# A change to a kernel

A Trainium2 kernel in raw Bass. Each change is traced through the code before it is run; then its result is given, and at the end why.

## The inputs

From the reference program:

~~~python
kernel_name = 'mk_gnn_ffn_d1_gnn_r8_32ab7c'
~~~

The reference program's inputs, by name, type and shape:

~~~text
x: float32 [12500, 256]
src: int32 [212500]
dst: int32 [212500]
L0_gnn_W_layer: float32 [256, 256]
L0_gnn_b_layer: float32 [256]
L0_gnn_w_a1: float32 [1, 256]
L0_gnn_b_a1: float32 [1]
L0_gnn_w_a2: float32 [1, 256]
L0_gnn_b_a2: float32 [1]
L0_ffn_W_gat: float32 [256, 16]
L0_ffn_att_src: float32 [4, 4]
L0_ffn_att_dst: float32 [4, 4]
L0_ffn_b_gat: float32 [16]
L0_ffn_ln_gamma: float32 [16]
L0_ffn_ln_beta: float32 [16]
L0_ffn_W1: float32 [4, 256, 512]
L0_ffn_b1: float32 [4, 512]
L0_ffn_W2: float32 [4, 512, 256]
L0_ffn_b2: float32 [4, 256]
L0_ffn_edge_index: int32 [2, 131072]
~~~

## The kernel

This version passes the check below. Parts that the changes do not touch are left out, as marked.

~~~python
from contextlib import ExitStack, contextmanager
import numpy as np
import concourse.bass as bass
from concourse import mybir
FP32 = mybir.dt.float32
I32 = mybir.dt.int32
BF16 = mybir.dt.bfloat16
ALU = mybir.AluOpType
ACT = mybir.ActivationFunctionType
AX = mybir.AxisListType
P = 128
NODES = 12500
D = 256
TILES = -(-NODES // P)
PADDED = TILES * P
LAST = NODES - (TILES - 1) * P
# ... lines 17 to 20 left out
HE = HEADS * EXPERTS
# ... lines 22 to 27 left out
GW_IN = 24
ROW = D + 1
U = 16
class Graph:
    def __init__(self, edges, step_unit):
# ... lines 33 to 35 left out
        self.steps = U * -(-(self.tiles + TILES - 1) // U)
        self.jj = -(-(self.cols + TILES) // P)
        self.q = self.jj * P
GNN = Graph(212500, U)
CHUNKS = -(-GNN.steps // P)
LAST_STEPS = GNN.steps - (CHUNKS - 1) * P
CHUNK_ASKS, CHUNK_DONE = 10, 62
EXP_FIRST, EXP_EVERY, EXP_MEANWHILE = 36, 7, 11
GATE = Graph(131072, U)
class Tally:
# ... lines 46 to 48 left out
    def add(self, ins, k=1):
        ins.then_inc(self.sem, k)
# ... lines 51 to 59 left out
def loop(eng, count, *tallies):
    starts, made = [t.n for t, _ in tallies], [t.made for t, _ in tallies]
    with eng.Fori(0, count) as i:
# ... lines 63 to 84 left out
def program(nc, a, out, consts):
    ctx = ExitStack()
    with ctx:
# ... lines 88 to 94 left out
        stash = dram("stash", (GNN.steps // 8, P, 8, D))
        x1_rows = dram("x1_rows", (PADDED, D))
        xT_tiles = dram("xT_tiles", (TILES, P, 2 * P))
        gate_table = dram("gate_table", (PADDED, GW_IN))
        y_rows = dram("y_rows", (PADDED, EXPERTS * D))
        gate_blocks = dram("gate_blocks", (P, GATE.jj), I32)
        gate_blocks_f = dram("gate_blocks_f", (1, GATE.q))
        last_steps = dram("last_steps", (TILES, 1), I32)
        R1 = sb("R1", [P, GATE.q * GW_IN])
        WK = sb("WK", [P, 17552])
        FK = sb("FK", [P, GATE.q])
        FI = sb("FI", [P, GATE.q])
        S, E, A = WK[:, 0:4112], WK[:, 4112:11792], WK[:, 11792:17552]
        sort_bufs = [S[:, 0:W], S[:, W:2 * W]]
        spare = E[:, 0:1024]
        XR = R1[:, 0:TILES * D].rearrange("p (t d) -> p t d", d=D)
        ACC = R1[:, 0:TILES * 257].rearrange("p (t d) -> p t d", d=257)
        G = R1[:, :].rearrange("p (q w) -> p q w", w=GW_IN)
        KS = A[:, 0:GNN.q]
        GI, SC = A[:, GNN.q:2 * GNN.q], A[:, 2 * GNN.q:3 * GNN.q]
        ident, iota_row = sb("ident", [P, P]), sb("iota_row", [P, P])
        signs, part_id = sb("signs", [P, 8]), sb("part_id", [P, 1])
        stat = sb("stat", [P, TILES, 2])
        rstd, shift = sb("rstd", [P, TILES]), sb("shift", [P, TILES])
        eps = sb("eps", [P, 1])
        att, att_prod = sb("att", [P, 2, HE]), sb("att_prod", [P, 2, HE])
        gate_w = sb("gate_w", [P, 2, GW_IN])
        idx_slots = sb("idx_slots", [P, U], I32)
        waited = sb("waited", [P, 1 + 2 * GNN.steps // U])
        ones_row = sb("ones_row", [1, P])
        state = sb("state", [1, 4])
        joined, factor = sb("joined", [1, 2]), sb("factor", [P, 4])
        joined_block = sb("joined_block", [1, 1], I32)
        step_blocks = sb("step_blocks", [1, P], I32)
        col, row, carry = sb("col", [P, 2]), sb("row", [1, 2 * P]), sb("carry", [1, P + 1])
        ccol = sb("ccol", [P, 1])
        ps = ctx.enter_context(nc.psum_tensor("ps", [P, 8 * 512], FP32))
        nb = A[:, GNN.q:]
        xn = [nb[:, s * 256:(s + 1) * 256] for s in range(2)]
        xT = [nb[:, 512 + s * 256:768 + s * 256] for s in range(2)]
        lin = [nb[:, 1024 + s * 258:1024 + (s + 1) * 258] for s in range(2)]
# ... lines 136 to 139 left out
        proj = nb[:, 2400:2916].rearrange("p (k n) -> p k n", k=2)
        bias_row = nb[0:1, 2916:3174]
        bn = E[:, 1024:1024 + 6 * TILES].rearrange("p (t s) -> p t s", s=6)
        psT = [ps[:, 2048 + s * 512:2048 + s * 512 + 256] for s in range(2)]
        psL = [ps[:, 3072 + s * 512:3072 + s * 512 + 258] for s in range(2)]
# ... lines 145 to 150 left out
        xn_ready, xn_turned, xT_ready = sem("xn_ready"), sem("xn_turned"), sem("xT_ready")
        lin_ready, lin_copied = sem("lin_ready"), sem("lin_copied")
        rows_out = [sem(f"rows_out{s}") for s in range(2)]
# ... lines 154 to 157 left out
        landed = [sem(f"landed{s}") for s in range(U)]
        rows_kept = sem("rows_kept")
        blocks_ready = sem("blocks_ready")
# ... lines 161 to 172 left out
        y_ready, y_copied = sem("y_ready"), sem("y_copied")
        y_out = [sem(f"y_out{s}") for s in range(2)]
        exp_ready, exp_done = sem("exp_ready"), sem("exp_done")
        agg_ready, agg_done = sem("agg_ready"), sem("agg_done")
        messages_ready, high_ready, rest_ready = sem("messages_ready"), sem("high_ready"), sem("rest_ready")
        middle_ready, low_ready = sem("middle_ready"), sem("low_ready")
        gate_in, gates_need = sem("gate_in"), sem("gates_need")
        fin_in = [sem(f"fin_in{s}") for s in range(4)]
        fin_ready = sem("fin_ready")
        fin_out = [sem(f"fin_out{s}") for s in range(4)]
        block = ctx.enter_context(nc.Block())
        NP2 = TILES // 2
        GATE_KEPT = 2 * GATE.steps // U
        GNN_HOTS = GNN.steps
        f_scan = [WK[:, i * GATE.q:(i + 1) * GATE.q] for i in range(13)]
        R1_FREE = TILES * 257
        first_rows = R1[:, R1_FREE:R1_FREE + U * ROW].rearrange("p (s w) -> p s w", w=ROW)
        gbuf = [v.rearrange("p (s w) -> p s w", w=257) for v in
                (S[:, 0:U * 257], E[:, 2048:2048 + U * 257])]
        hot = E[:, 0:U * P].rearrange("p (s n) -> p s n", n=P)
# ... lines 193 to 199 stand in the diff
        SEVENS = TILES // SEVEN
        norm7 = [S[:, s * 2048:s * 2048 + SEVEN * D] for s in range(2)]
        xT7 = [A[:, s * 2048:s * 2048 + SEVEN * D] for s in range(2)]
        table7 = [E[:, s * 512:s * 512 + SEVEN * GW_IN] for s in range(2)]
        ps7 = [ps[:, 2048 + s * 512:2048 + s * 512 + SEVEN * GW_IN] for s in range(2)]
        w1 = WK[:, 0:4096].rearrange("p (k f) -> p k f", k=2)
        w2 = WK[:, 4096:8192].rearrange("p (c d) -> p c d", d=D)
        hidT = WK[:, 8192:10240].rearrange("p (s f n) -> p s f n", s=2, f=4)
        xe = WK[:, 10240:11264].rearrange("p (s t k n) -> p s t k n", s=2, t=2, k=2)
# ... lines 209 to 215 stand in the diff
        rest = WK[:, 17120:17440].rearrange("p (h s w) -> p h s w", h=2, w=20)
        def tiles_of(first, n):
            return WK[:, first:first + TILES * n].rearrange("p (t n) -> p t n", n=n)
        sums, agg, squares = tiles_of(6400, 20), tiles_of(8400, HE), tiles_of(10000, HE)
        den, scores, gates, beaten = (tiles_of(11600 + 400 * i, 4) for i in range(4))
        mu, var = WK[:, 13200:13200 + TILES], WK[:, 13300:13300 + TILES]
        gat_bias, gamma, beta = (WK[:, 13400 + HE * i:13400 + HE * (i + 1)] for i in range(3))
        yin = R1[:, 0:4096].rearrange("p (s n) -> p s n", s=4)
        x1in, mixed = (R1[:, 4096 + 1024 * i:5120 + 1024 * i].rearrange("p (s n) -> p s n", s=4) for i in range(2))
        GROUPS = TILES // 2
        @block.sync
        def _(sp):
            for dst_, src_ in ((ident, consts["ident"]), (iota_row, consts["iota_row"]),
                               (signs, consts["signs"]), (part_id, consts["part_id"])):
                sp.dma_start(dst_[:, :], src_).then_inc(consts_in, 16)
            sp.wait_ge(filled, 4)
            def load_keys(rows, cols, parts):
                n = rows.shape[0] // parts
                r, c = (sort_bufs[i].bitcast(I32) for i in range(2))
                sp.dma_start(r[0:parts, 0:n], rows.rearrange("(p c) -> p c", p=parts)).then_inc(keys_in, 16)
# ... lines 236 to 238 left out
            x_tiles = a["x"][0:(TILES - 1) * P, :].rearrange("(t p) d -> p t d", p=P)
            for c in range(7):
                n = 14 if c < 6 else 13
                sp.dma_start(XR[:, 14 * c:14 * c + n, :], x_tiles[:, 14 * c:14 * c + n, :]).then_inc(x_in[c], 16)
            sp.dma_start(XR[0:LAST, TILES - 1, :], a["x"][(TILES - 1) * P:, :]).then_inc(x_in[6], 16)
# ... lines 244 to 249 left out
            sp.dma_start(bias_row[0:1, 0:D], a["b_layer"].rearrange("(o n) -> o n", o=1)).then_inc(w_in, 16)
            for i, name in enumerate(("b_a2", "b_a1")):
                sp.dma_start(ba[:, i:i + 1], a[name].rearrange("(o n) -> o n", o=1)).then_inc(w_in, 16)
            def rows(table, width, base, pair):
                for s in range(2):
                    sp.wait_ge(lin_copied, base + pair * 2 + s + 1)
                    sp.dma_start(table[bass.ds((pair * 2 + s) * P, P), :], lin[s][:, 0:width]).then_inc(rows_out[s], 16)
                    if table is h_table:
                        sp.dma_start(table[bass.ds((pair * 2 + s) * P + PADDED, P), :],
                                     lin[s][:, 1:1 + width]).then_inc(rows_out[s], 16)
            with sp.Fori(0, NP2) as i:
# ... lines 261 to 264 left out
            for w, name in enumerate(("att_src", "att_dst")):
                sp.dma_start(att[:, w, :], a[name].rearrange("h e -> (h e)").partition_broadcast(P)).then_inc(gate_w_in, 16)
# ... lines 267 to 273 left out
            with sp.Fori(1, GNN.steps // 32) as i:
# ... lines 275 to 277 left out
            sp.wait_ge(summed, GNN.steps)
            for s in range(2):
                sp.dma_start(xin[s], x_tiles[:, 7 * s:7 * s + 7, :]).then_inc(xg_in[s], 16)
            with sp.Fori(0, 5) as i:
# ... lines 282 to 288 left out
            sp.dma_start(xin[1][0:LAST, 6, :], a["x"][(TILES - 1) * P:, :]).then_inc(xg_last, 16)
# ... lines 290 to 294 left out
            with sp.Fori(0, SEVENS // 2) as i:
# ... lines 296 to 313 left out
            sp.dma_start(b2_all.rearrange("p e d -> p (e d)"),
                         a["b2"].rearrange("e d -> (e d)").partition_broadcast(P)).then_inc(weights_in, 16)
            def load_xe(g, s):
                sp.dma_start(xe[:, s].rearrange("p t k n -> p t (k n)"),
                             xT_tiles[bass.ds(g * 2, 2), :, :].rearrange("t p n -> p t n")).then_inc(xe_in[s], 16)
            def store_y(g, s):
                sp.dma_start(y_rows[bass.ds(g * 2 * P, 2 * P), :].rearrange("(t p) n -> p t n", p=P),
                             ystage[:, s].rearrange("p t e d -> p t (e d)")).then_inc(y_out[s], 16)
            load_xe(0, 0)
            load_xe(1, 1)
            def next_group(g, s, load):
                sp.wait_ge(y_copied, (g + 1) * EXPERTS)
                store_y(g, s)
                if load:
                    load_xe(g + 2, s)
            with sp.Fori(0, GROUPS // 2 - 1) as i:
                for s in range(2):
                    next_group(i * 2 + s, s, True)
            next_group(GROUPS - 3, 0, True)
            next_group(GROUPS - 2, 1, False)
            next_group(GROUPS - 1, 0, False)
            sp.wait_ge(blocks_ready, 1)
            sp.dma_start(gate_blocks, f_scan[11][:, 0:GATE.jj].bitcast(I32)).then_inc(gate_in, 16)
            sp.wait_ge(gate_in, 16)
            sp.dma_start(f_scan[12][0:1, :].bitcast(I32), gate_blocks.rearrange("p (o j) -> o (p j)", o=1)).then_inc(gate_in, 16)
# ... lines 339 to 354 stand in the diff
            def load_mix(t, s):
                sp.dma_start(yin[:, s, :], y_rows[bass.ds(t * P, P), :]).then_inc(fin_in[s], 16)
                sp.dma_start(x1in[:, s, :], x1_rows[bass.ds(t * P, P), :]).then_inc(fin_in[s], 16)
            for s in range(4):
                load_mix(s, s)
            with sp.Fori(0, 23) as i:
                for s in range(4):
                    sp.wait_ge(fin_out[s], 16 * (i + 1))
                    load_mix(4 * i + 4 + s, s)
            for s in range(2):
                sp.wait_ge(fin_out[s], 16 * 24)
                load_mix(96 + s, s)
        @block.gpsimd
        def _(pool):
            r, c = (sort_bufs[i].bitcast(I32) for i in range(2))
            pool.memset(waited[:, :], 0.0)
            pool.memset(r, PAD_ROW).then_inc(filled, 1)
            pool.memset(c, 0).then_inc(filled, 1)
            pool.memset(XR[:, TILES - 1, :], 0.0).then_inc(filled, 2)
            staged = Tally(idx_staged, 2 + 2 * GNN.steps // U)
            def hold(n):
                pool.tensor_tensor(waited[:, bass.ds(n, 1)] if not isinstance(n, int) else waited[:, n:n + 1], waited[:, 0:1], waited[:, 0:1], ALU.add)
            kept = Tally(rows_kept)
# ... lines 378 to 382 left out
            def gather_resident(g, table, idx, slot, dest):
                turns = g.steps // U
                base = slots_used[0]
                def keep(i, h):
# ... lines 387 to 389 left out
                def stage(i, h):
                    pool.wait_ge(idx_staged, staged.add(pool.tensor_copy(
                        idx_slots[:, 8 * h:8 * h + 8], idx[:, bass.ds(i * U + 8 * h, 8)])))
# ... lines 393 to 397 left out
                with loop(pool, turns - 1, (staged, 2), (kept, 2)) as i:
                    for h in range(2):
                        pool.wait_ge(rows_kept, keep(i, h))
                        stage(i + 1, h)
                for h in range(2):
                    keep(turns - 1, h)
                slots_used[0] += turns
            for s in range(2):
                pool.wait_ge(rows_out[s], 32 * NP2)
            def first_half(i, h, first):
                pool.wait_ge(idx_staged, 2 * i + h + 1)
                if not first:
# ... lines 410 to 416 left out
            with pool.Fori(1, GNN.steps // U) as i:
                for h in range(2):
                    first_half(i, h, False)
            slots_used[0] += GNN.steps // U
# ... lines 421 to 423 left out
            pool.wait_ge(norm_ready, TILES)
            pool.memset(R1[:, GATE.steps * GW_IN:], 0.0)
            gather_resident(GATE, gate_table, FI.bitcast(I32),
                            lambda h: gate_slots[:, 8 * h:8 * h + 8, :],
                            lambda i, h: G[:, bass.ds(i * U + 8 * h, 8), :])
            def rest_of(i, h):
                pool.wait_ge(high_ready, 2 * i + h + 1)
                pool.tensor_tensor(rest[:, h], G[:, bass.ds(i * U + 8 * h, 8), 0:20], parts[:, h, :, 0, :],
# ... lines 432 to 434 left out
                pool.tensor_tensor(parts[:, h, :, 2, :], rest[:, h], parts[:, h, :, 1, :],
                                   ALU.subtract).then_inc(low_ready, 1)
            rest_of(0, 0)
            with pool.Fori(0, GATE.steps // U) as i:
                low(i, 0)
                rest_of(i, 1)
                low(i, 1)
                rest_of(i + 1, 0)
        @block.scalar
        def _(act):
            act.wait_ge(stat_ready, 1)
            act.activation(rstd[:, :], stat[:, :, 1], ACT.Sqrt, bias=eps[:, :]).then_inc(std_ready, 1)
            for k in range(4):
                act.wait_ge(prep_turned, 4)
                act.copy(proj[:, k % 2, (k // 2) * P:(k // 2 + 1) * P], ps[:, 2048 + k * P:2048 + (k + 1) * P]).then_inc(prep_copied, 1)
            act.wait_ge(prep_turned, 5)
            for kd in range(2):
                act.copy(proj[:, kd, D:D + 2], ps[:, 2560 + 2 * kd:2562 + 2 * kd]).then_inc(prep_copied, 1)
            act.copy(bias_row[0:1, D:D + 2], ps[0:1, 3072:3074]).then_inc(prep_copied, 1)
            act.wait_ge(std_ready, 2)
# ... lines 455 to 481 stand in the diff
            def gathered(i):
                for h in range(2):
                    for s in range(8 * h, 8 * h + 8):
                        act.wait_ge(landed[s], (i + 1) * 16)
                    act.dma_start(stash[bass.ds(2 * i + h, 1)].rearrange("o p s d -> p (o s) d"),
                                  first_rows[:, 8 * h:8 * h + 8, 0:D]).then_inc(stashed[h], 16)
                    act.copy(SC[:, bass.ds(i * U + 8 * h, 8)],
                             first_rows[:, 8 * h:8 * h + 8, D]).then_inc(a_kept, 1)
                    stage(i + 1, h)
            def chunk_exps(c):
                act.wait_ge(exp_ready, c + 1)
                act.activation(c_scan[11], c_scan[11], ACT.Exp)
                act.activation(joined[0:1, 0:1], joined[0:1, 0:1], ACT.Exp).then_inc(exp_done, 1)
            for h in range(2):
                stage(0, h)
            with act.Fori(0, EXP_FIRST) as i:
                gathered(i)
            with act.Fori(0, EXP_MEANWHILE) as c:
                chunk_exps(c)
                with act.Fori(0, EXP_EVERY) as i:
                    gathered(c * EXP_EVERY + EXP_FIRST + i)
            with act.Fori(EXP_FIRST + EXP_MEANWHILE * EXP_EVERY, GNN.steps // U) as i:
                gathered(i)
            with act.Fori(EXP_MEANWHILE, CHUNKS) as c:
# ... lines 506 to 509 left out
            def normalise_seven(g, s, first):
                if not first:
                    act.wait_ge(norm_turned, 4 * g - 4)
                for z in range(SEVEN):
                    normalise(norm7[s][:, z * D:(z + 1) * D], ACC, g * SEVEN + z).then_inc(norm_ready, 1)
            def keep_table(g, s, i):
                act.wait_ge(table_summed, g + 1)
                if i is not None:
                    act.wait_ge(table_out[s], i * 16)
                act.copy(table7[s], ps7[s]).then_inc(table_ready, 1)
# ... lines 520 to 525 left out
            with act.Fori(1, SEVENS // 2 - 1) as i:
# ... lines 527 to 533 left out
            def gelu(n, e, first):
                if not first:
# ... lines 536 to 542 left out
            with act.Fori(1, GROUPS) as g:
                for e in range(EXPERTS):
                    gelu(g * EXPERTS + e, e, False)
            for hd in range(HEADS):
                act.wait_ge(exp_ready, CHUNKS + 1 + hd)
                act.activation(f_scan[10], f_scan[9], ACT.Exp).then_inc(exp_done, 1)
            act.wait_ge(messages_ready, 1)
            def high(i, h, first=False):
                if not first:
                    act.wait_ge(agg_ready, 2 * i + h - 1)
                act.copy(parts[:, h, :, 0, :], G[:, bass.ds(i * U + 8 * h, 8), 0:20]).then_inc(high_ready, 1)
            def middle(i, h):
                act.wait_ge(rest_ready, 2 * i + h + 1)
                act.copy(parts[:, h, :, 1, :], rest[:, h]).then_inc(middle_ready, 1)
# ... lines 557 to 561 left out
            with act.Fori(1, GATE.steps // U) as i:
# ... lines 563 to 570 left out
            def store(t, s, rows=P):
                act.wait_ge(fin_ready, t + 1)
                o = out[bass.ds(t * P, P), :] if rows == P else out[(TILES - 1) * P:, :]
                act.dma_start(o, mixed[0:rows, s, :]).then_inc(fin_out[s], 16)
            with act.Fori(0, 24) as i:
# ... lines 576 to 582 left out
        def _(dve):
            done, ask = Tally(dve_done), Tally(to_turn)
            def link(ins, tally=None):
                tally = tally or done
                dve.wait_ge(tally.sem, tally.add(ins))
# ... lines 588 to 591 left out
            dve.memset(ones_row[:, :], 1.0).then_inc(dve_done, 1)
            done.local = 2
            dve.wait_ge(consts_in, 64)
            for c in range(7):
                dve.wait_ge(x_in[c], 16 if c < 6 else 32)
                with loop(dve, 2, (done, 7)) as i:
                    for s in range(7):
                        t = 14 * c + 7 * i + s
                        done.add(dve.bn_stats(bn[:, bass.ds(t, 1), :].rearrange("p o s -> p (o s)"),
                                              XR[:, bass.ds(t, 1), :].rearrange("p o d -> p (o d)")))
# ... lines 602 to 616 left out
            dve.engine_nop().then_inc(stat_ready, 1)
# ... lines 618 to 620 left out
            dve.tensor_add(bias_row[0:1, D:D + 2], bias_row[0:1, D:D + 2], ba).then_inc(proj_ready, 1)
            def sort(g):
                cur = [0]
                n = g.edges // (HEADER_PARTS if g is GNN else P)
                parts = HEADER_PARTS if g is GNN else P
                r, c = (sort_bufs[i].bitcast(I32) for i in range(2))
# ... lines 627 to 677 left out
            def spread(g, keys):
# ... lines 679 to 682 left out
                bufs = [E[:, i * g.q:(i + 1) * g.q].bitcast(I32) for i in range(4)]
                cu, at = keys.bitcast(I32), -1
                for bit in range(6, -1, -1):
# ... lines 686 to 692 left out
                    o = new if bit else keys.bitcast(I32)
# ... lines 694 to 701 left out
            def gather_index(g, keys, dest, scratch, last):
                k_int = keys.bitcast(I32)
                e0, e1, e2 = (scratch[:, i * g.q:(i + 1) * g.q].bitcast(I32) for i in range(3))
                link(dve.tensor_scalar(e0, k_int, LOW, None, ALU.bitwise_and))
                link(dve.tensor_scalar(e1, k_int, 14, LOW, ALU.logical_shift_right, ALU.bitwise_and))
                link(dve.tensor_scalar(e2, e0, 0, None, ALU.is_equal))
                link(dve.tensor_scalar(e1, e1, 1 + PADDED if g is GNN else 1, None, ALU.add))
                link(dve.tensor_tensor(e1, e1, e2, ALU.mult))
                link(dve.tensor_tensor(e0, e0, e1, ALU.add))
                last(dve.tensor_scalar(dest.bitcast(I32), e0, -1, 0, ALU.add, ALU.max))
            for s in range(2):
                dve.wait_ge(rows_out[s], 32 * NP2)
            gather_index(GNN, KS, GI, E, lambda ins: ins.then_inc(idx_ready, 1))
            link(dve.memset(SC[:, GNN.steps:], 0.0))
            r, c = (sort_bufs[i].bitcast(I32) for i in range(2))
# ... lines 717 to 720 left out
            sort(GATE)
            spread(GATE, FK[:, :])
            gather_index(GATE, FK[:, :], FI[:, :], E, link)
            dve.wait_ge(gate_w_in, 48)
            for w in range(2):
                link(dve.tensor_tensor(att_prod[:, :, :], gate_w[:, :, 0:HE], att[:, w:w + 1, :].broadcast_to([P, 2, HE]), ALU.mult))
                link(dve.tensor_reduce(gate_w[:, :, HE + 4 * w:HE + 4 * w + 4],
                                       att_prod[:, :, :].rearrange("p k (h e) -> p k h e", e=EXPERTS), AX.X, ALU.add))
            dve.engine_nop().then_inc(gate_w_ready, 1)
# ... lines 730 to 732 left out
            def seg_scan(res, d0, d1, op0, op1, neutral, reverse=False, state=None):
# ... lines 734 to 736 left out
                link(dve.tensor_reduce(col[:, 1:2], d0, AX.X, ALU.min))
# ... lines 738 to 741 left out
                if state is None:
# ... lines 743 to 746 left out
                link(dve.tensor_tensor_scan(v(o), v(row[:, P:2 * P]), v(row[:, 0:P]),
                                            neutral if state is None else state, op0, op1), ask)
                if state is not None:
                    link(dve.tensor_copy(state, carry[0:1, P:P + 1]))
                answer()
                link(dve.tensor_copy(ccol[:, :], ps[:, 0:1]))
                link(dve.tensor_tensor_scan(v(res), v(d0), v(d1), ccol[:, :], op0, op1))
# ... lines 754 to 762 left out
            def block_of_steps(g, keys_f, dest, tmp):
                link(dve.tensor_reduce(tmp[:, 0:g.jj], keys_f.rearrange("p (j n) -> p j n", n=P), AX.X, ALU.max))
                link(dve.tensor_scalar(tmp[:, 0:g.jj].bitcast(I32), tmp[:, 0:g.jj].bitcast(I32), 21, 127,
                                       ALU.logical_shift_right, ALU.bitwise_and))
                dve.tensor_scalar(dest[:, 0:g.jj].bitcast(I32), tmp[:, 0:g.jj].bitcast(I32), TILES - 1, None,
                                  ALU.min).then_inc(blocks_ready, 1)
            def marks_of(g, kf, tmp, head, edge, reset, nhead, reset_next):
                link(dve.tensor_scalar(tmp.bitcast(I32), kf.bitcast(I32), TAG | LOW, None, ALU.bitwise_and))
                link(dve.tensor_scalar(head, tmp, TAG_FLOAT, None, ALU.is_equal))
                link(dve.tensor_scalar(edge, tmp, TAG_FLOAT, None, ALU.is_gt if g is GNN else ALU.is_ge))
# ... lines 773 to 802 left out
            dve.engine_nop().then_inc(ones_set, 1)
            done.add(dve.memset(R1[:, 0:TILES * 257], 0.0))
# ... lines 805 to 809 left out
            def chunk_weights(c, kept):
# ... lines 811 to 813 left out
                link(dve.tensor_scalar(T1.bitcast(I32), c_keys.bitcast(I32), 14, 127,
                                       ALU.logical_shift_right, ALU.bitwise_and))
                link(dve.tensor_copy(c_rows, T1.bitcast(I32)))
                last_key = state[0:1, 3:4]
                link(dve.tensor_scalar(joined_block[:, :], last_key.bitcast(I32), 14, 127,
                                       ALU.logical_shift_right, ALU.bitwise_and))
                link(dve.tensor_copy(joined[0:1, 1:2], joined_block[:, :]))
                link(dve.tensor_scalar(joined_block[:, :], last_key.bitcast(I32), 21, 127,
# ... lines 822 to 825 left out
                link(dve.tensor_scalar(T1.bitcast(I32), KF.bitcast(I32), TAG | LOW, None, ALU.bitwise_and))
                done.add(dve.tensor_scalar(HD, T1, TAG_FLOAT, None, ALU.is_equal))
                done.add(dve.tensor_scalar(ED, T1, TAG_FLOAT, None, ALU.is_gt))
                link(dve.tensor_reduce(col[:, 0:1], KF, AX.X, ALU.max))
# ... lines 830 to 837 left out
                link(dve.tensor_scalar(step_blocks[:, :], row[0:1, 0:P].bitcast(I32), 21, 127,
                                       ALU.logical_shift_right, ALU.bitwise_and))
                link(dve.tensor_reduce(row[0:1, P:P + 1], row[0:1, 0:P], AX.X, ALU.max))
                link(dve.tensor_tensor(last_key, last_key, row[0:1, P:P + 1], ALU.max))
                link(dve.tensor_scalar(step_blocks[:, :], step_blocks[:, :], TILES - 1, None, ALU.min))
# ... lines 843 to 848 left out
                link(dve.tensor_tensor(factor[:, 2:3], part_id[:, :], factor[:, 1:2], ALU.is_equal))
# ... lines 850 to 852 left out
                _, (b,) = nc.values_load_multi_w_load_instructions(
                    joined_block[0:1, 0:1], engines=[mybir.EngineType.DVE], min_val=0, max_val=TILES - 1)
# ... lines 855 to 857 left out
            def one_hot(i, s):
                hots.add(dve.tensor_scalar(hot[:, s, :], iota_row[:, :], c_rows[:, bass.ds(i * U + s, 1)],
                                           c_weights[:, bass.ds(i * U + s, 1)], ALU.is_equal, ALU.mult))
            def add_turn(c, i, more):
                _, blocks = nc.values_load_multi_w_load_instructions(
                    step_blocks[0:1, bass.ds(i * U, U)],
                    engines=[mybir.EngineType.DVE], min_val=0, max_val=TILES - 1,
                    skip_runtime_bounds_check_because="the blocks are masked and clamped to 0..TILES - 1")
                for h in range(2):
                    for s in range(8):
                        b = blocks[8 * h + s]
                        dve.wait_ge(summed, c * P + i * U + 8 * h + s + 1)
# ... lines 870 to 875 left out
            def chunk(c, turns, kept):
# ... lines 877 to 879 left out
                with loop(dve, turns - 1, (hots, U), (adds, U)) as i:
                    add_turn(c, i, True)
                add_turn(c, turns - 1, False)
            with loop(dve, CHUNKS - 1, (done, CHUNK_DONE), (ask, CHUNK_ASKS), (back, CHUNK_ASKS), (hots, P), (adds, P)) as c:
                chunk(c, P // U, (c + 1) * 2 * P // U)
            chunk(CHUNKS - 1, LAST_STEPS // U, 2 * GNN.steps // U)
            rden = E[:, 3970:3970 + TILES]
# ... lines 887 to 907 left out
            dve.engine_nop().then_inc(stat_ready, 1)
            scales(3)
            def keep_turned(g, s, i):
                if i is not None:
# ... lines 912 to 918 left out
                keep_turned(s, s, None)
            with dve.Fori(1, SEVENS // 2) as i:
                for s in range(2):
                    keep_turned(2 * i + s, s, i)
            dve.wait_ge(weights_in, 16 * 5)
            ys = Tally(y_copied)
            def y_copy(n, e, s):
                dve.wait_ge(y_ready, n + 1)
                ys.add(dve.tensor_tensor(ystage[:, s, :, e, :],
                                         ps[:, 2048 + e * 512:2560 + e * 512].rearrange("p (t d) -> p t d", t=2),
                                         b2_all[:, e:e + 1, :].broadcast_to([P, 2, D]), ALU.add))
            for g in range(2):
                for e in range(EXPERTS):
                    y_copy(g * EXPERTS + e, e, g)
            with loop(dve, GROUPS // 2 - 1, (ys, 8)) as i:
                for s in range(2):
                    dve.wait_ge(y_out[s], 16 * (i + 1))
                    for e in range(EXPERTS):
                        y_copy((2 * i + 2 + s) * EXPERTS + e, e, s)
            dve.wait_ge(y_out[0], 16 * (GROUPS // 2))
# ... lines 939 to 960 stand in the diff
                link(dve.engine_nop(), ask)
                to_scan(GATE, fVD)
                attention(0.2, fH, fE, fRS, fNH, fRN, fVD, fVS, fVD, fV2, fMF, fMB, fT1, fX, CHUNKS + 1 + hd)
                answer()
                link(dve.tensor_copy(G[:, :, HE + hd].rearrange("p (k j) -> p j k", j=GATE.jj),
                                     ps[:, 0:GATE.q].rearrange("p (j k) -> p j k", k=P)),
                     ask if hd < HEADS - 1 else None)
            for hd in range(HEADS):
# ... lines 969 to 983 stand in the diff
                rows = FK[:, bass.ds(i * U + 8 * h, 8)].rearrange("p (s o) -> p s o", o=1)
                hots2.add(dve.tensor_tensor(plain_hot[:, 8 * h:8 * h + 8, :], iota_row[:, :].rearrange("p (o n) -> p o n", o=1)
                                            .broadcast_to([P, 8, P]), rows.broadcast_to([P, 8, P]), ALU.is_equal))
            def keep_sums(i, h):
                dve.wait_ge(agg_ready, 2 * i + h + 1)
                dve.tensor_reduce(G[:, bass.ds(i * U + 8 * h, 8), 0:20],
                                  ps[:, h * 512:h * 512 + 480].rearrange("p (s k w) -> p s w k", k=3, w=20),
                                  AX.X, ALU.add).then_inc(agg_done, 1)
            dve.engine_nop().then_inc(agg_done, 2)
            plain_hots(0, 0)
            plain_hots(0, 1)
            turns = GATE.steps // U
            with loop(dve, turns - 1, (hots2, 2)) as i:
                for h in range(2):
                    keep_sums(i, h)
                    plain_hots(i + 1, h)
            for h in range(2):
                keep_sums(turns - 1, h)
            dve.wait_ge(agg_done, 2 * turns + 2)
            for w in range(20):
                ch = G[:, 0:GATE.steps, w]
                link(dve.tensor_tensor_scan(ch, keep[:, 0:GATE.steps], ch, 0.0, ALU.mult, ALU.add))
            dve.wait_ge(gate_in, 96)
            with loop(dve, TILES // 7, (done, 7)) as i:
                _, lasts = nc.values_load_multi_w_load_instructions(
                    last_row[0:1, bass.ds(i * 7, 7)], engines=[mybir.EngineType.DVE],
                    min_val=0, max_val=GATE.steps - 1)
                for s in range(7):
                    done.add(dve.tensor_copy(sums[:, bass.ds((i * 7 + s), 1), :].rearrange("p o w -> p (o w)"),
                                             R1[:, bass.ds(lasts[s] * GW_IN, 20)]))
            dve.wait_ge(dve_done, done.n)
            dve.wait_ge(gates_need, 48)
            link(dve.tensor_scalar(den, sums[:, :, HE:HE + 4], 1e-16, None, ALU.add))
            link(dve.reciprocal(den, den))
            for hd in range(HEADS):
                link(dve.tensor_tensor(agg[:, :, hd * 4:hd * 4 + 4], sums[:, :, hd * 4:hd * 4 + 4],
                                       den[:, :, hd:hd + 1].broadcast_to([P, TILES, 4]), ALU.mult))
            def per_score(v):
                return v.rearrange("p (o n) -> p o n", o=1).broadcast_to([P, TILES, HE])
            link(dve.tensor_tensor(agg, agg, per_score(gat_bias), ALU.add))
            link(dve.tensor_reduce(mu, agg, AX.X, ALU.add))
            link(dve.tensor_scalar(mu, mu, 1.0 / HE, None, ALU.mult))
            mu3 = mu.rearrange("p (t o) -> p t o", o=1).broadcast_to([P, TILES, HE])
            link(dve.tensor_tensor(agg, agg, mu3, ALU.subtract))
            link(dve.tensor_tensor(squares, agg, agg, ALU.mult))
            link(dve.tensor_reduce(var, squares, AX.X, ALU.add))
# ... lines 1030 to 1033 left out
            link(dve.tensor_tensor(agg, agg, per_score(gamma), ALU.mult))
            link(dve.tensor_tensor(agg, agg, per_score(beta), ALU.add))
            link(dve.tensor_reduce(scores, agg.rearrange("p t (h e) -> p t e h", e=EXPERTS), AX.X, ALU.add))
# ... lines 1037 to 1044 left out
            link(dve.tensor_reduce(mu, scores, AX.X, ALU.max))
            mu4 = mu.rearrange("p (t o) -> p t o", o=1).broadcast_to([P, TILES, EXPERTS])
# ... lines 1047 to 1050 left out
            link(dve.tensor_reduce(mu, beaten, AX.X, ALU.add))
            link(dve.reciprocal(mu, mu))
            link(dve.tensor_tensor(gates, beaten, mu4, ALU.mult))
            dve.engine_nop().then_inc(blocks_ready, 1)
# ... lines 1055 to 1066 left out
                for s in range(4):
                    mix(4 * i + s, s, i + 1)
            for s in range(2):
                mix(96 + s, s, 25)
        @block.tensor
        def _(pe):
            asked = Tally(to_turn)
            def asked_for():
                pe.wait_ge(to_turn, asked.pass_by())
            pe.wait_ge(consts_in, 64)
            pe.wait_ge(w_in, 16 * 7)
            pe.wait_ge(dve_done, 2)
            for k in range(4):
                kd, kn = k % 2, k // 2
                pe.transpose(ps[:, 2048 + k * P:2048 + (k + 1) * P], w_nat[:, kn, kd * P:(kd + 1) * P],
                             ident[:, :]).then_inc(prep_turned, 1)
            for kd in range(2):
                for kn in range(2):
                    pe.matmul(ps[:, 2560 + 2 * kd:2562 + 2 * kd], w_nat[:, kn, kd * P:(kd + 1) * P], wa[:, kn, :],
                              start=kn == 0, stop=kn == 1)
            for kn in range(2):
# ... lines 1088 to 1113 stand in the diff
                    for i in range(16):
                        ins = pe.transpose(ps[:, i * P:(i + 1) * P], sort_bufs[c][:, i * P:(i + 1) * P], ident[:, :])
                        if i in (7, 15):
                            ins.then_inc(turned, 1)
            def turn(source, g):
                asked_for()
                v = source.rearrange("p (k j) -> p j k", j=g.jj)
                for j in range(g.jj):
                    ins = pe.transpose(ps[:, j * P:(j + 1) * P], v[:, j, :], ident[:, :])
                ins.then_inc(turned, 1)
            def turn_back(source, g):
                asked_for()
                for j in range(g.jj):
                    ins = pe.transpose(ps[:, j * P:(j + 1) * P], source[:, j * P:(j + 1) * P], ident[:, :])
                ins.then_inc(turned, 1)
            def carries():
                asked_for()
                pe.transpose(ps[0:1, 0:P], col[:, 0:1], ident[:, :])
                pe.transpose(ps[0:1, P:2 * P], col[:, 1:2], ident[:, :]).then_inc(turned, 1)
            def carry_back(first):
                asked_for()
                pe.matmul(ps[:, 0:1], carry[0:1, first:first + P], ident[0:1, 0:1],
                          start=True, stop=True).then_inc(turned, 1)
            def first_flags():
                asked_for()
                pe.transpose(ps[0:1, 0:P], col[:, 0:1], ident[:, :]).then_inc(turned, 1)
# ... lines 1140 to 1146 left out
            def chunk(c, turns):
                asked_for()
                pe.transpose(ps[:, 0:P], c_keys, ident[:, :])
                pe.transpose(ps[:, 512:512 + P], c_scores, ident[:, :]).then_inc(turned, 1)
# ... lines 1151 to 1153 left out
                pe.transpose(ps[:, 0:P], c_scan[11], ident[:, :])
                pe.matmul(ps[:, 512:514], ones_row[:, :], joined[:, :], start=True, stop=True).then_inc(turned, 1)
                with pe.Fori(0, turns) as i:
                    for s in range(32):
# ... lines 1158 to 1162 left out
                        pe.matmul(ps[:, (s % 8) * 512:(s % 8) * 512 + 257], hot[:, s % U, :],
                                  gbuf[s // U][:, s % U, :], start=True, stop=True).then_inc(summed, 1)
# ... lines 1165 to 1168 left out
            pe.wait_ge(added, GNN.steps + 8)
            def turn_seven(g, s, first):
                for z in range(SEVEN):
                    if not first and z % 2 == 0:
                        pe.wait_ge(xT7_ready, 4 * g - 4 + z // 2 + 1)
                    pe.wait_ge(norm_ready, g * SEVEN + z + 1)
                    for k in range(2):
                        part = slice(z * D + k * P, z * D + (k + 1) * P)
                        ins = pe.transpose(ps[:, part], norm7[s][:, part], ident[:, :])
                    if z % 2 or z == SEVEN - 1:
                        ins.then_inc(norm_turned, 1)
            def project_seven(g, s, first):
                pe.wait_ge(xT7_ready, 4 * g + 4)
                if not first:
                    pe.wait_ge(table_ready, g - 1)
                for z in range(SEVEN):
                    for k in range(2):
                        ins = pe.matmul(ps7[s][:, z * GW_IN:(z + 1) * GW_IN],
                                        xT7[s][:, z * D + k * P:z * D + (k + 1) * P], gate_w[:, k, :],
                                        start=k == 0, stop=k == 1)
                ins.then_inc(table_summed, 1)
# ... lines 1190 to 1194 left out
            with pe.Fori(1, SEVENS // 2 - 1) as i:
# ... lines 1196 to 1203 left out
            def hidden(n, e, s, first):
                for f in range(4):
                    if not first:
                        pe.wait_ge(gelu_done, (n - 2) * 4 + (f | 1) + 1)
                    for k in range(2):
                        ins = pe.matmul(ps[:, (e % 2) * 1024 + f * 256:(e % 2) * 1024 + (f + 1) * 256],
                                        w1[:, k, e * HID + f * P:e * HID + (f + 1) * P],
                                        xe[:, s, :, k, :], start=k == 0, stop=k == 1)
                    ins.then_inc(hid_ready, 1)
            def outputs(n, e, first):
                pe.wait_ge(gelu_done, (n + 1) * 4)
                if not first:
                    pe.wait_ge(y_copied, n - 3)
                for t in range(2):
                    for f in range(4):
                        ins = pe.matmul(ps[:, 2048 + e * 512 + t * 256:2048 + e * 512 + (t + 1) * 256],
                                        hidT[:, e % 2, f, t * P:(t + 1) * P], w2[:, 4 * e + f, :],
                                        start=f == 0, stop=f == 3)
                ins.then_inc(y_ready, 1)
            def group(g, s, first_group, i=None):
                for e in range(EXPERTS):
# ... lines 1225 to 1227 left out
                    elif i is not None:
# ... lines 1229 to 1235 left out
            with pe.Fori(1, GROUPS // 2) as i:
# ... lines 1237 to 1239 left out
            turn(FK[:, :], GATE)
            first_flags()
            for hd in range(HEADS):
                turn(G[:, :, HE + hd], GATE)
                turn(G[:, :, HE + 4 + hd], GATE)
                attention_turns()
                turn_back(f_scan[10], GATE)
            with pe.Fori(0, GATE.steps // U) as i:
                for h in range(2):
# ... lines 1249 to 1251 left out
                    for s in range(8):
                        ins = pe.matmul(ps[:, h * 512 + s * 60:h * 512 + (s + 1) * 60], plain_hot[:, 8 * h + s, :],
                                        parts[:, h, s].rearrange("p k w -> p (k w)"), start=True, stop=True)
                    ins.then_inc(agg_ready, 1)
def shape_constants():
# ... lines 1257 to 1260 left out
    return {
        "ident": np.eye(P, dtype=np.float32),
        "iota_row": np.tile(part.astype(np.float32), (P, 1)),
        "signs": signs.astype(np.float32),
        "part_id": part.astype(np.float32)[:, None],
# ... lines 1266 to 1284 left out
~~~

## The check

Each version is built for the chip and then run in the instruction-level simulator with its race detector on. The run must end, and the outputs must be finite and agree with the reference within bounds. A version can fail by a data race, a semaphore race, a deadlock, NaN or inf, wrong values, a read of memory that it has not written, or a refusal by the build. The simulator fills memory that was never written with NaN and refuses most reads of bytes that still belong to an earlier tile.

## Change 1, to the kernel above

~~~diff
--- before.py
+++ after.py
@@ -193,7 +193,7 @@
         c_scan = [R1[:, R1_FREE + U * ROW + i * P:R1_FREE + U * ROW + (i + 1) * P] for i in range(8)]
         c_scan += [E[:, 6160 + i * P:6160 + (i + 1) * P] for i in range(8)]
         c_keys, c_scores, c_rows, c_weights = c_scan[12:16]
-        gate_slots = WK[:, 16400:16400 + U * GW_IN].rearrange("p (s w) -> p s w", w=GW_IN)
+        gate_slots = WK[:, 16640:16640 + U * GW_IN].rearrange("p (s w) -> p s w", w=GW_IN)
         xin = [E[:, 4096 + s * 1792:4096 + (s + 1) * 1792].rearrange("p (t d) -> p t d", d=D)
                for s in range(2)]
         SEVEN = 7
@@ -209,7 +209,7 @@
         ystage = WK[:, 11264:15360].rearrange("p (s t e d) -> p s t e d", s=2, t=2, e=EXPERTS)
         b2_all = WK[:, 15360:16384].rearrange("p (e d) -> p e d", e=EXPERTS)
         b1_cols = sb("b1_cols", [P, 16])
-        keep, block_rows = f_scan[11], f_scan[12]
+        keep, block_rows = FI, f_scan[12]
         last_col, last_row = sb("last_col", [P, 1], I32), sb("last_row", [1, TILES], I32)
         plain_hot = E[:, 0:U * P // 2].bitcast(BF16).rearrange("p (s n) -> p s n", n=P)
         parts = WK[:, 16640:17120].bitcast(BF16).rearrange("p (h s k w) -> p h s k w", h=2, k=3, w=20)
@@ -339,16 +339,16 @@
             sp.wait_ge(blocks_ready, 2)
             sp.dma_start(gate_blocks_f, f_scan[11][0:1, :]).then_inc(gate_in, 16)
             sp.wait_ge(gate_in, 48)
+            sp.dma_start(block_rows, gate_blocks_f[0, :].partition_broadcast(P)).then_inc(gate_in, 16)
             sp.wait_ge(blocks_ready, 3)
-            sp.dma_start(block_rows, gate_blocks_f[0, :].partition_broadcast(P)).then_inc(gate_in, 16)
-            sp.wait_ge(blocks_ready, 4)
-            for ap_, name in ((gat_bias, "b_gat"), (gamma, "ln_gamma"), (beta, "ln_beta")):
-                sp.dma_start(ap_, a[name].partition_broadcast(P)).then_inc(gates_need, 16)
             sp.dma_start(last_steps, last_col[0:TILES, :],
                          allow_slow_non_contiguous=True).then_inc(gate_in, 16)
             sp.wait_ge(gate_in, 80)
             sp.dma_start(last_row[:, :], last_steps.rearrange("t o -> o t"),
                          allow_slow_non_contiguous=True).then_inc(gate_in, 16)
+            sp.wait_ge(blocks_ready, 4)
+            for ap_, name in ((gat_bias, "b_gat"), (gamma, "ln_gamma"), (beta, "ln_beta")):
+                sp.dma_start(ap_, a[name].partition_broadcast(P)).then_inc(gates_need, 16)
             for s in range(2):
                 sp.wait_ge(y_out[s], 16 * (GROUPS // 2 + (1 - s)))
             sp.wait_ge(blocks_ready, 5)
@@ -455,27 +455,31 @@
             def normalise(dest, src, t):
                 return act.activation(dest, src[:, bass.ds(t, 1), 0:D].rearrange("p o d -> p (o d)"), ACT.Identity,
                                       bias=shift[:, bass.ds(t, 1)], scale=rstd[:, bass.ds(t, 1)])
-            def pair(i, first):
+            def norm_x(t, s, first=False):
+                if not first:
+                    act.wait_ge(xn_turned, t - 1)
+                normalise(xn[s], XR, t).then_inc(xn_ready, 1)
+            def keep_xT(t, s, first=False):
+                act.wait_ge(xn_turned, t + 1)
+                if not first:
+                    act.wait_ge(lin_ready, t - 1)
+                act.copy(xT[s], psT[s]).then_inc(xT_ready, 1)
+            def keep_lin(t, s, i=None):
+                act.wait_ge(lin_ready, t + 1)
+                if i is not None:
+                    act.wait_ge(rows_out[s], i * 32)
+                act.copy(lin[s], psL[s]).then_inc(lin_copied, 1)
+            norm_x(0, 0, True); norm_x(1, 1, True); keep_xT(0, 0, True)
+            norm_x(2, 0); keep_xT(1, 1, True); keep_lin(0, 0)
+            norm_x(3, 1); keep_xT(2, 0); keep_lin(1, 1)
+            with act.Fori(1, NP2 - 1) as i:
                 for s in range(2):
-                    t = i * 2 + s
-                    if not first:
-                        act.wait_ge(xn_turned, t - 1)
-                    normalise(xn[s], XR, t).then_inc(xn_ready, 1)
-                for s in range(2):
-                    t = i * 2 + s
-                    act.wait_ge(xn_turned, t + 1)
-                    if not first:
-                        act.wait_ge(lin_ready, t - 1)
-                    act.copy(xT[s], psT[s]).then_inc(xT_ready, 1)
-                for s in range(2):
-                    t = i * 2 + s
-                    act.wait_ge(lin_ready, t + 1)
-                    if not first:
-                        act.wait_ge(rows_out[s], i * 32)
-                    act.copy(lin[s], psL[s]).then_inc(lin_copied, 1)
-            pair(0, True)
-            with act.Fori(1, NP2) as i:
-                pair(i, False)
+                    norm_x(2 * i + 2 + s, s)
+                    keep_xT(2 * i + 1 + s, 1 - s)
+                    keep_lin(2 * i + s, s, i)
+            keep_xT(TILES - 1, 1)
+            keep_lin(TILES - 2, 0, NP2 - 1)
+            keep_lin(TILES - 1, 1, NP2 - 1)
             act.wait_ge(idx_ready, 1)
             def stage(i, h):
                 act.copy(idx_slots[:, 8 * h:8 * h + 8], GI.bitcast(I32)[:, bass.ds(i * U + 8 * h, 8)]).then_inc(idx_staged, 1)
@@ -939,22 +943,30 @@
             for e in range(EXPERTS):
                 y_copy((GROUPS - 1) * EXPERTS + e, e, 0)
             fKF, fH, fE, fRS, fRN, fNH, fVS, fVD, fV2, fT1, fX, fMF, fMB = f_scan
-            dve.wait_ge(rows_kept, GATE_KEPT)
             for s in range(2):
                 dve.wait_ge(y_out[s], 16 * (GROUPS // 2 + (1 - s)))
             link(dve.engine_nop(), ask)
             to_scan(GATE, fKF)
             marks_of(GATE, fKF, fT1, fH, fE, fRS, fNH, fRN)
             block_of_steps(GATE, fKF, fMF, fMB)
-            link(dve.tensor_scalar(FI[:, :].bitcast(I32), FK[:, :].bitcast(I32), 14, 127,
+            link(dve.tensor_scalar(fX.bitcast(I32), FK[:, :].bitcast(I32), 14, 127,
                                    ALU.logical_shift_right, ALU.bitwise_and))
-            link(dve.tensor_copy(FK[:, :], FI[:, :].bitcast(I32)))
+            link(dve.tensor_copy(FK[:, :], fX.bitcast(I32)))
             dve.wait_ge(gate_in, 32)
             link(dve.tensor_copy(fMF[0:1, :], fMB[0:1, :].bitcast(I32)))
             link(dve.tensor_tensor_scan(fMB[0:1, :], fMF[0:1, :], fMF[0:1, :], 0.0, ALU.max, ALU.max))
             link(dve.tensor_copy(fMF[0:1, :], fMB[0:1, :]))
             dve.engine_nop().then_inc(blocks_ready, 1)
-            dve.wait_ge(gate_in, 48)
+            dve.wait_ge(gate_in, 64)
+            n = GATE.steps
+            upto = fX[:, 0:n]
+            link(dve.tensor_scalar(upto, block_rows[:, 0:n], part_id[:, :], None, ALU.is_le))
+            link(dve.tensor_reduce(ccol[:, :], upto, AX.X, ALU.add))
+            link(dve.tensor_scalar(last_col[:, :], ccol[:, :], -1.0, None, ALU.add))
+            dve.engine_nop().then_inc(blocks_ready, 1)
+            dve.wait_ge(rows_kept, GATE_KEPT)
+            link(dve.memset(keep[:, 0:1], 0.0))
+            link(dve.tensor_tensor(keep[:, 1:n], block_rows[:, 1:n], block_rows[:, 0:n - 1], ALU.is_equal))
             link(dve.engine_nop(), ask)
             for hd in range(HEADS):
                 to_scan(GATE, fVS)
@@ -969,15 +981,6 @@
                 part = G[:, :, hd * 4:hd * 4 + 4]
                 link(dve.tensor_tensor(part, part, G[:, :, HE + hd:HE + hd + 1].broadcast_to([P, GATE.q, 4]), ALU.mult))
             dve.engine_nop().then_inc(messages_ready, 1)
-            dve.engine_nop().then_inc(blocks_ready, 1)
-            dve.wait_ge(gate_in, 64)
-            n = GATE.steps
-            link(dve.memset(keep[:, 0:1], 0.0))
-            link(dve.tensor_tensor(keep[:, 1:n], block_rows[:, 1:n], block_rows[:, 0:n - 1], ALU.is_equal))
-            upto = f_scan[10][:, 0:n]
-            link(dve.tensor_scalar(upto, block_rows[:, 0:n], part_id[:, :], None, ALU.is_le))
-            link(dve.tensor_reduce(ccol[:, :], upto, AX.X, ALU.add))
-            link(dve.tensor_scalar(last_col[:, :], ccol[:, :], -1.0, None, ALU.add))
             dve.engine_nop().then_inc(blocks_ready, 1)
             hots2 = Tally(hot_ready, hots.n)
             def plain_hots(i, h):
@@ -1088,26 +1091,29 @@
                 ins = pe.matmul(ps[0:1, 3072:3074], bcol[:, kn:kn + 1], wa[:, kn, :], start=kn == 0, stop=kn == 1)
             ins.then_inc(prep_turned, 1)
             pe.wait_ge(proj_ready, 1)
-            def pair(i, first):
+            def turn_x(t, s, first=False):
+                pe.wait_ge(xn_ready, t + 1)
+                if not first:
+                    pe.wait_ge(xT_ready, t - 1)
+                for k in range(2):
+                    ins = pe.transpose(psT[s][:, k * P:(k + 1) * P], xn[s][:, k * P:(k + 1) * P], ident[:, :])
+                ins.then_inc(xn_turned, 1)
+            def project_x(t, s, first=False):
+                pe.wait_ge(xT_ready, t + 1)
+                if not first:
+                    pe.wait_ge(lin_copied, t - 1)
+                for k in range(2):
+                    pe.matmul(psL[s], xT[s][:, k * P:(k + 1) * P], proj[:, k, :], start=k == 0, stop=False)
+                pe.matmul(psL[s], ones_row[:, :], bias_row[:, :], start=False, stop=True).then_inc(lin_ready, 1)
+            turn_x(0, 0, True); turn_x(1, 1, True)
+            project_x(0, 0, True); turn_x(2, 0); project_x(1, 1, True)
+            with pe.Fori(1, NP2 - 1) as i:
                 for s in range(2):
-                    t = i * 2 + s
-                    pe.wait_ge(xn_ready, t + 1)
-                    if not first:
-                        pe.wait_ge(xT_ready, t - 1)
-                    for k in range(2):
-                        ins = pe.transpose(psT[s][:, k * P:(k + 1) * P], xn[s][:, k * P:(k + 1) * P], ident[:, :])
-                    ins.then_inc(xn_turned, 1)
-                for s in range(2):
-                    t = i * 2 + s
-                    pe.wait_ge(xT_ready, t + 1)
-                    if not first:
-                        pe.wait_ge(lin_copied, t - 1)
-                    for k in range(2):
-                        pe.matmul(psL[s], xT[s][:, k * P:(k + 1) * P], proj[:, k, :], start=k == 0, stop=False)
-                    pe.matmul(psL[s], ones_row[:, :], bias_row[:, :], start=False, stop=True).then_inc(lin_ready, 1)
-            pair(0, True)
-            with pe.Fori(1, NP2) as i:
-                pair(i, False)
+                    turn_x(2 * i + 1 + s, 1 - s)
+                    project_x(2 * i + s, s)
+            turn_x(TILES - 1, 1)
+            project_x(TILES - 2, 0)
+            project_x(TILES - 1, 1)
             def sort_turns():
                 for c in turn_buffers():
                     asked_for()
~~~

### Trace

1. Diff, hunk by hunk.
 - `gate_slots` moves from WK column 16400 to 16640.
 - `keep` becomes `FI` instead of `f_scan[11]`.
 - SP: the `block_rows` DMA moves before `blocks_ready` 3. `last_steps` and `last_row` follow at 3, and the three small loads wait for 4.
 - ACT: `pair` is split into `norm_x`, `keep_xT` and `keep_lin`, software-pipelined over `xn`, `xT`, `lin`, `psT`, `psL`.
 - DVE: the `rows_kept` wait moves down, the key shift goes through `fX`, and `last_col` and `keep` are computed before attention. One nop and the old block go.
 - PE: `pair` is split into `turn_x` and `project_x`.

2. Sizes. `c_scan` reaches R1 column 98*257 + 16*257 + 1024 = 30322 and R1 has `GATE.q * GW_IN` columns, so q >= 1264. Thirteen `f_scan` pieces must fit 17552, so q <= 1350. With q a multiple of 128, q = 1280. Hence `f_scan[10]` = 12800..14080, [11] = 14080..15360, [12] = 15360..16640.

3. Does the new `gate_slots` (16640..17024) collide with anything live during the gather? `f_scan` ends exactly at 16640, so DVE's early scan work no longer touches it. The old 16400 lay inside `f_scan[12]`. `b2_all` ends at 16384 and `ystage` at 15360. `xT7` lies at 11792 + 2048 + 1792 = 15632 or below. `rest` starts at 17120. `parts` (16640..17120) does overlap. It is first written by `high`, after `act.wait_ge(messages_ready, 1)`, which DVE raises after its `rows_kept` wait. `SC` also covers this range, but it belongs to the GNN phase, and the old place lay in it as well. The pool starts the gather only after `pool.wait_ge(norm_ready, TILES)`, which ACT raises in the normalising that follows the chunks. This closes.

4. Can DVE start the scans while the gather still runs? `to_scan(GATE, fKF)` and `marks_of` work on FK, `f_scan`, PSUM and small buffers by their arguments. The interior of `to_scan` is left out. PE's `turn(FK[:, :], GATE)` and `first_flags()` read FK and `col`. The first read of G is `turn(G[:, :, HE + hd], GATE)`, behind the `asked_for()` fed by `link(dve.engine_nop(), ask)`. That link now stands after `dve.wait_ge(rows_kept, GATE_KEPT)`, so G is ordered transitively. DVE's own reads of G come later still.

5. The FI overwrite. The pool reads `idx` in `stage`, and each stage waits on its own completion through `idx_staged`. The last `keep(turns - 1, h)` calls come after every stage. `GATE_KEPT` is `2 * GATE.steps // U`, two per turn, so the full count means all FI reads have finished. `link(dve.memset(keep[:, 0:1], 0.0))` follows that wait, and the `is_equal` write follows too. The earlier key shift no longer touches FI: it writes `fX` and `FK` is copied from it, both linked. `fX` lies inside `ystage`, and both `y_out` waits stand before the scans. FI has q = 1280 FP32 columns, and `keep[:, 0:GATE.steps]` fits.

6. `block_rows` = `fMB`. Does the earlier DMA hit live data? DVE's last uses are `tensor_copy(fMF[0:1, :], fMB[0:1, :])`, linked, and then the nop giving `blocks_ready` 2. SP waits for 2, stores `gate_blocks_f`, waits for `gate_in` 48, then loads `block_rows`. DVE waits for 64 before reading. The attention call takes `fMF` and `fMB` as arguments and may overwrite `block_rows`, so every reader must come first. The `is_le` and `is_equal` instructions are both linked before the attention ask. The later scans read `keep`, now FI. No reader of `block_rows` is printed after that. `fMF` was read by the `gate_blocks_f` store, complete at 48, so overwriting it later is safe as well.

7. Counts of `blocks_ready`: `block_of_steps` 1, nop after the max scan 2, nop after `last_col` 3, nop after `messages_ready` 4, nop after gates 5. The removed nop is balanced by the new one, and SP waits for 1, 2, 3, 4, 5 in that order. `gate_in`: 16, 32, 48, 64 (`block_rows`), 80 (`last_steps`), 96 (`last_row`). Can another DMA meet a threshold early? `last_steps` is issued only after `blocks_ready` 3, which DVE gives after 64, and `last_row` only after 80. Never are two increments open on that semaphore, which meets the warning in the Trainium skill's DMA page about two DMAs sharing one. There is no cycle either: `block_rows` depends only on 48.

8. The small loads write columns from 13400, inside `fX`. They wait for 4, after all heads. `fX` is last read by PE's `turn_back(f_scan[10], GATE)`, whose answer DVE awaits. `upto` in `fX` and `ccol` are consumed by linked instructions, and `last_col` is complete before the nop. `mu`, `var` and `sums` are written later still. Operands of the moved instructions are the same SBUF forms as before. Only `keep` has a new home, also SBUF with 128 partitions.

9. ACT and PE pipeline, TILES = 98, NP2 = 49. ACT starts n0, n1, k0, n2, k1, L0, n3, k2, L1. At i = 1: n4, k3, L2, n5, k4, L3. At i = 47: n96, k95, L94, n97, k96, L95. Tail: k97, L96, L97. PE: t0, t1, p0, t2, p1; i = 1: t3, p2, t4, p3; i = 47: t95, p94, t96, p95; tail t97, p96, p97. Every tile occurs once, and each semaphore rises in tile order. Slots: `keep_xT(2 * i + 1 + s, 1 - s)` puts odd tiles in slot 1, as `turn_x` does.

10. Does it deadlock? n2 needs t0, k1 needs t1, L0 needs p0, which needs k0. t2 needs n2 and k0. k2 needs t2 and p0. p1 needs k1. t3 needs n3 and k1. p2 needs k2 and L0. n4 needs t2; k3 needs t3 and p1; L2 needs p2 and `rows_out[0] >= 32`. Pair 0 gives that: `rows` issues two 16-counts per slot for `h_table`, after `lin_copied` 1. t4 needs n4 and k2. At the middle, i = 24: n50 needs t48, k49 needs t49 and p47, L48 needs p48 and 768 = 24*32. Each need lies earlier in the partner's order. At the end, L96 and L97 wait for 48*32, and 48 stores precede. No cycle.

11. Reuse and banks. `norm_x(t)` waits `xn_turned >= t - 1`, so turn t-2 has read that slot. `turn_x(t)` waits `xT_ready >= t - 1`, so copy t-2 has left its `psT` bank (4 or 5). `project_x(t)` waits `lin_copied >= t - 1`, freeing its `psL` bank (6 or 7). `keep_xT(t)` waits `lin_ready >= t - 1`, freeing `xT[s]`. The Trainium skill's PSUM page reports a collision for two engines on one bank and quadrant. Here PE and ACT never share a bank without such a wait. Prologue calls with `True` concern first uses only; the preparation banks are behind `proj_ready`, unchanged.

12. Weighing. No fault was found. The riskiest new access is `keep` written into FI while the gather reads its indices there; `dve.wait_ge(rows_kept, GATE_KEPT)` closes it. Next comes `gate_slots`, which starts exactly where `f_scan` ends. Left-out interiors (`to_scan`, `keep`) leave some doubt. The forecast is a pass.

Verdict before the run: it passes the check (chance of passing: 88 in 100).

### Result

The version passed the check.

## Why change 1 passed

A near version failed with a data race:

~~~text
RaceCondition: Single-core race (core 0)
WRITE(WK) without proper synchronization with prior op READ(WK) which is Pool instruction #3791, but this WRITE is only synchronized with Pool instructions through #8. The current op is SDMA packets on HWDGE queue of SP (qSPDynamicHW) engines 0 (#610 on engine 0).
Prior Instruction I-812 :  PL TensorCopy wait:S[landed7]>=3088 out=[dt.float32@R1_set+29184:[[30720, 128], [1, 192]]] in=[dt.float32@WK_set+16400:[[17552, 128], [1, 192]]]  update:S[rows_kept]++1
[cut]
~~~

From that version to this one:

~~~diff
--- before.py
+++ after.py
@@ -194,5 +194,5 @@
         c_scan += [E[:, 6160 + i * P:6160 + (i + 1) * P] for i in range(8)]
         c_keys, c_scores, c_rows, c_weights = c_scan[12:16]
-        gate_slots = WK[:, 16400:16400 + U * GW_IN].rearrange("p (s w) -> p s w", w=GW_IN)
+        gate_slots = WK[:, 16640:16640 + U * GW_IN].rearrange("p (s w) -> p s w", w=GW_IN)
         xin = [E[:, 4096 + s * 1792:4096 + (s + 1) * 1792].rearrange("p (t d) -> p t d", d=D)
                for s in range(2)]
~~~

The fragile spot is the buffer into which the gather lands its rows while the gate scans begin.

This change moves `dve.wait_ge(rows_kept, GATE_KEPT)` from before `to_scan(GATE, fKF)` to just before `keep` is written. Until then it also held back `blocks_ready` 1, and so SP's load into `f_scan[12][0:1, :]`. The message gives R1 as 30720 columns, so `GATE.q` is 30720/24 = 1280 and `f_scan[12]` is WK 15360 to 16640. The old `gate_slots` was 16400 to 16784, so 240 columns overlapped.

The near version differs only in that line. Its message names I-812, a Pool TensorCopy that reads 192 columns from `WK_set+16400` and raises `rows_kept`, against a write on SP's queue synchronized with Pool only through #8. The writing DMA is not named; likely it is the row load into `f_scan[12]`, with the later `block_rows` load hitting the same columns.

Starting at 16640, `gate_slots` ends at 17024, clear of every `f_scan` piece. The later buffer it still overlaps, `parts` from 16640, is written after `messages_ready`, which DVE raises after `rows_kept`. FI, now `keep`, is also written after that wait.

The rule is in the code: until `rows_kept` reaches `GATE_KEPT`, early work may not write `gate_slots`, FI or G. The message shows the breach for `gate_slots`.

The trace in hindsight. The forecast was right. Step 3 decided it: it places the old 16400 "inside `f_scan[12]`" and the new slots past the end of the scans. It speaks of DVE's scan work; the near run shows an SP DMA meeting the overlap first.

Step 10 is false in "and 48 stores precede": 48*32 = 1536 is 96 increments of 16, so 96 DMAs per slot, two per pair as the step itself says. The conclusion stands.

Step 12 ranks the FI write above `gate_slots`; the near run shows that the slots were the place that broke.

Step 4 rested on the left-out `to_scan`, and step 10 on SP's left-out `h_table` loop lines. The pass settles both in the simulator; no chip run is shown.

To carry over. When a wait is moved later so that work can start early, list every buffer the wait was protecting, and compare its column range with what the early work writes, including DMAs on other queues released through a chain of semaphores.
